# A change to a kernel

A Trainium2 kernel in Tile. Each change is traced through the code before it is run; then its result is given, and at the end why.

## The inputs

The reference program's inputs, by name, type and shape:

~~~text
L0_attn_hidden_states: float32 [16, 512, 256]
L0_attn_W_in: float32 [256, 1024]
L0_attn_conv_w: float32 [4, 512]
L0_attn_conv_b: float32 [512]
L0_attn_W_x: float32 [512, 48]
L0_attn_W_dt: float32 [16, 512]
L0_attn_b_dt: float32 [512]
L0_attn_A_log: float32 [512, 16]
L0_attn_D: float32 [512]
L0_attn_W_out: float32 [512, 256]
L0_ffn_w_gate: float32 [704, 256]
L0_ffn_w_up: float32 [704, 256]
L0_ffn_w_down: float32 [256, 704]
L1_attn_Wq: float32 [256, 256]
L1_attn_bq: float32 [256]
L1_attn_Wk: float32 [256, 256]
L1_attn_bk: float32 [256]
L1_attn_Wv: float32 [256, 256]
L1_attn_bv: float32 [256]
L1_attn_Wo: float32 [256, 256]
L1_attn_bo: float32 [256]
L1_ffn_base_w: float32 [256, 256]
L1_ffn_base_b: float32 [256]
L1_ffn_lora_A: float32 [256, 8]
L1_ffn_lora_B: float32 [8, 8, 256]
L1_ffn_router_w: float32 [8, 256]
L1_ffn_router_b: float32 [8]
~~~

## The kernel

This version passes the check below. Parts that the changes do not touch are left out, as marked.

~~~python
from contextlib import ExitStack
import concourse.bass as bass
import concourse.tile as tile
from concourse import mybir
from concourse._compat import with_exitstack
from concourse.masks import make_identity
F32 = mybir.dt.float32
BF16 = mybir.dt.bfloat16
AF = mybir.ActivationFunctionType
ALU = mybir.AluOpType
AX = mybir.AxisListType
PSUM = bass.MemoryType.PSUM
P = 128
NB, SEQ, D = 16, 512, 256
NC4 = SEQ // P
KD = D // P
DFF = 704
KF = 6
BLK = 16
DI = 512
NDC = DI // P
NS = 16
DTR = 16
DCONV = 4
NH, HD = 16, 16
NE, NR = 8, 8
NX = NE * NR + 1
EPS = 1e-5
MASKED = -1e30
# ... lines 30 to 61 left out
):
    nc = tc.nc
    const = ctx.enter_context(tc.tile_pool(name="const", bufs=1))
    ident = const.tile([P, P], F32, name="ident")
    make_identity(nc, ident)
    ones = const.tile([1, P], F32, name="ones")
    nc.gpsimd.memset(ones, 1.0)
    eps = const.tile([P, 1], F32, name="eps")
    nc.gpsimd.memset(eps, EPS)
    xs = []
    for b in range(NB):
        xb = const.tile([P, NC4, D], F32, name=f"x{b}", tag=f"x{b}")
        xs.append(xb)
    def load_x(b):
        nc.sync.dma_start(out=xs[b], in_=hidden[b].rearrange("(c p) d -> p c d", p=P))
    def store_x(b):
        nc.sync.dma_start(out=out[b].rearrange("(c p) d -> p c d", p=P), in_=xs[b])
    def layernorm(b):
        x = xs[b]
        st = lnp.tile([P, NC4, 6], F32, name="st", tag="st")
        mv = lnp.tile([P, NC4, 2], F32, name="mv", tag="mv")
# ... lines 83 to 85 left out
        sd = lnp.tile([P, NC4], F32, name="sd", tag="sd")
        nc.scalar.activation(sd, mv[:, :, 1], AF.Sqrt, bias=eps)
        rs = lnp.tile([P, NC4], F32, name="rs", tag="rs")
        nc.vector.reciprocal(rs, sd)
        xh = lnp.tile([P, NC4, D], F32, name="xh", tag="xw")
        for c in range(NC4):
            nc.vector.tensor_scalar(
                xh[:, c, :], x[:, c, :], mv[:, c, 0:1], rs[:, c : c + 1],
                op0=ALU.subtract, op1=ALU.mult,
            )
        return xh
    def transpose_seq(xh, dst, psum_pool, tag, order=lambda ins: ins):
        for k in range(KD):
            pt = psum_pool.tile([P, SEQ], F32, name="pt", tag=tag)
            for c in range(NC4):
                order(nc.tensor.transpose(
                    pt[:, c * P : (c + 1) * P], xh[:, c, k * P : (k + 1) * P], ident
                ))
            nc.scalar.copy(dst[:, k, :], pt)
    BIG = float(2 ** 22)
    def quantise(pool, src, dst, n):
# ... lines 107 to 109 left out
        ns = pool.tile([P, nb], F32, name="ns", tag="q_ns")
# ... lines 111 to 114 left out
        ri = pool.tile([P, nb], F32, name="ri", tag="q_ri")
        nc.vector.reciprocal(ri, ns)
        nc.vector.tensor_scalar(ri, ri, 2.0 ** -24 - 1.0, None, op0=ALU.mult)
        v = pool.tile([P, n], F32, name="v", tag="q_v")
        v3 = v.rearrange("p (n k) -> p n k", k=BLK)
        nc.vector.tensor_tensor(
            v3, s3, ri.unsqueeze(2).to_broadcast([P, nb, BLK]), op=ALU.mult
        )
        c = pool.tile([P, n], F32, name="c", tag="q_c")
        nc.scalar.activation(c, v, AF.Abs, scale=BIG)
        yield
        nc.vector.scalar_tensor_tensor(v, c, 1.5 * BIG, v, op0=ALU.max, op1=ALU.add)
        nc.vector.scalar_tensor_tensor(v, c, 1.5 * BIG, v, op0=ALU.max, op1=ALU.subtract)
        nc.vector.tensor_tensor(
            d3, v3, ns.unsqueeze(2).to_broadcast([P, nb, BLK]), op=ALU.mult
        )
    def ffn_weights(wpool):
        wgT = wpool.tile([P, KD, DFF], F32, name="wgT")
        wuT = wpool.tile([P, KD, DFF], F32, name="wuT")
        wdT = wpool.tile([P, KF, D], F32, name="wdT")
        nc.vector.memset(wdT[64:, KF - 1, :], 0.0)
        with tc.tile_pool(name="wq", bufs=1) as wq, tc.tile_pool(
            name="wq_ps", bufs=2, space=PSUM
        ) as wps:
            nfull = DFF // P
            rest = DFF - nfull * P
            for src, dst in ((w_gate, wgT), (w_up, wuT)):
                raw = wq.tile([P, KF, D], F32, name="raw", tag="raw", bufs=2)
# ... lines 143 to 148 left out
                q = wq.tile([P, KF, D], F32, name="q", tag="q", bufs=2)
# ... lines 150 to 154 left out
                for k in range(KD):
                    for c0, c1 in ((0, 4), (4, KF)):
                        pt = wps.tile([P, 4, P], F32, name="pt", tag="pt")
# ... lines 158 to 166 left out
            raw = wq.tile([P, KD, DFF], F32, name="rawd", tag="raw", bufs=2)
            nc.sync.dma_start(out=raw, in_=w_down.rearrange("(c p) k -> p c k", p=P))
            q = wq.tile([P, KD, DFF], F32, name="qd", tag="q", bufs=2)
# ... lines 170 to 174 left out
            for f in range(KF):
                fw = min(P, DFF - f * P)
                pt = wps.tile([P, 4, P], F32, name="pt", tag="pt")
# ... lines 178 to 185 left out
    def ffn_phase(weights, first):
        wgT, wuT, wdT = weights
        HF = DFF // 2
        with tc.tile_pool(name="f", bufs=2) as fp, tc.tile_pool(
            name="f_ps", bufs=2, space=PSUM
        ) as ps:
            xTs, hs, hqs = {}, {}, {}
            def make_x(b):
                xh = layernorm(b)
                xq = fp.tile([P, NC4, D], F32, name="xq", tag="xq")
                yield from quantise(
                    fp, xh.rearrange("p c d -> p (c d)"),
                    xq.rearrange("p c d -> p (c d)"), NC4 * D,
                )
                yield
                xT = fp.tile([P, KD, SEQ], F32, name="xT", tag="xT")
                transpose_seq(xq, xT, ps, "tr")
                xTs[b] = xT
            def make_h(b, pair, j):
                xT, h = xTs[b], hs[b, pair]
                c = pair * 2 + j
                for half in range(2):
                    cols = slice(half * HF, (half + 1) * HF)
                    g = ps.tile([P, HF], F32, name="g", tag="g")
                    u = ps.tile([P, HF], F32, name="u", tag="u")
# ... lines 211 to 216 left out
                    sl = fp.tile([P, HF], F32, name="sl", tag="sl", bufs=3)
                    nc.scalar.activation(sl, g, AF.Silu)
                    nc.vector.tensor_tensor(h[:, j, cols], sl, u, op=ALU.mult)
            def quantise_h(b, pair):
                h = hs.pop((b, pair))
                hq = fp.tile([P, 2, DFF], F32, name="hq", tag="hq")
                hqs[b, pair] = hq
                yield from quantise(
                    fp, h.rearrange("p c f -> p (c f)"),
                    hq.rearrange("p c f -> p (c f)"), 2 * DFF,
                )
            def make_o(b, pair, j):
                hq = hqs[b, pair]
                c = pair * 2 + j
                hT = fp.tile([P, KF, P], F32, name="hT", tag="hT")
                for f0, f1 in ((0, 4), (4, KF)):
                    pt = ps.tile([P, 4, P], F32, name="pt", tag="tr")
# ... lines 234 to 243 left out
                o = ps.tile([P, D], F32, name="o", tag="o")
# ... lines 245 to 254 left out
            if first:
                for b in range(min(3, NB)):
                    load_x(b)
            for _ in make_x(0):
                pass
            units = [(b, pair) for b in range(NB) for pair in range(2)]
            ahead = iter(())
            for n in range(len(units) + 2):
                H = units[n] if n < len(units) else None
                Q = units[n - 1] if 0 <= n - 1 < len(units) else None
                O = units[n - 2] if n >= 2 else None
                if H and H[1] == 0:
                    if first and H[0] + 3 < NB:
                        load_x(H[0] + 3)
                    ahead = make_x(H[0] + 1) if H[0] + 1 < NB else iter(())
                quant = quantise_h(*Q) if Q else iter(())
                if H:
                    hs[H] = fp.tile([P, 2, DFF], F32, name="h", tag="h")
                    make_h(*H, 0)
                next(quant, None)
                if O:
                    make_o(*O, 0)
                next(ahead, None)
                if H:
                    make_h(*H, 1)
                next(quant, None)
                if O:
                    make_o(*O, 1)
                    del hqs[O]
                next(ahead, None)
    def mamba_phase():
        with tc.tile_pool(name="mw", bufs=1) as mw, tc.tile_pool(
            name="m1", bufs=1
        ) as m1, tc.tile_pool(name="m2", bufs=2) as m2, tc.tile_pool(
            name="m_y", bufs=1, space=PSUM
        ) as ps_y, tc.tile_pool(name="m_da", bufs=4, space=PSUM) as ps_da, tc.tile_pool(
            name="m_ps", bufs=2, space=PSUM
        ) as ps, tc.tile_pool(name="m_d", bufs=2, space=bass.MemoryType.DRAM) as md:
            def act(out, in_, func, **kw):
                return tc.keep_in_program_order(nc.scalar.activation(out, in_, func, **kw))
            w_in = mw.tile([P, KD, 2 * DI], F32, name="w_in")
            nc.sync.dma_start(out=w_in, in_=W_in.rearrange("(k p) f -> p k f", p=P))
            w_x = mw.tile([P, NDC, P], F32, name="w_x")
# ... lines 298 to 304 left out
            w_dt = mw.tile([P, DI], F32, name="w_dt")
            nc.vector.memset(w_dt, 0.0)
            nc.sync.dma_start(out=w_dt[:DTR, :], in_=W_dt)
            w_out = mw.tile([P, NDC, D], F32, name="w_out")
            nc.sync.dma_start(out=w_out, in_=W_out.rearrange("(c p) f -> p c f", p=P))
            cw = mw.tile([P, NDC, DCONV], F32, name="cw")
            nc.sync.dma_start(out=cw, in_=conv_wT.rearrange("(c p) k -> p c k", p=P))
            a_neg = mw.tile([P, NDC, NS], F32, name="a_neg")
            nc.sync.dma_start(out=a_neg, in_=A_log.rearrange("(c p) n -> p c n", p=P))
            act(a_neg, a_neg, AF.Exp)
            nc.vector.tensor_scalar(a_neg, a_neg, -1.0, None, op0=ALU.mult)
            vecs = {}
            for name, src in (("cb", conv_b), ("bdt", b_dt), ("dsk", D_skip)):
                t = mw.tile([P, NDC], F32, name=name)
                nc.sync.dma_start(out=t, in_=src.rearrange("(c p) -> p c", p=P))
                vecs[name] = t
            dskd = mw.tile([P, NDC, P], F32, name="dskd")
            cwd = mw.tile([P, NDC, DCONV, P], F32, name="cwd")
            for c in range(NDC):
                nc.vector.tensor_scalar(
                    dskd[:, c, :], ident, vecs["dsk"][:, c : c + 1], None, op0=ALU.mult
                )
                for k in range(DCONV):
                    nc.vector.tensor_scalar(
                        cwd[:, c, k, :], ident, cw[:, c, k : k + 1], None, op0=ALU.mult
                    )
            xps = []
            for i in range(2):
                xp = mw.tile([P, SEQ + DCONV - 1], F32, name=f"xp{i}")
                nc.gpsimd.memset(xp[:, : DCONV - 1], 0.0)
                xps.append(xp)
            state, xTs, zss, rows, norms, bds, xhs = {}, {}, {}, {}, {}, {}, {}
            def mm():
                return ps.tile([P, SEQ], F32, name="p", tag="mm")
            def in_proj(xT, f):
                p = mm()
                for k in range(KD):
                    nc.tensor.matmul(
                        p, lhsT=w_in[:, k, f * P : (f + 1) * P], rhs=xT[:, k, :],
                        start=(k == 0), stop=(k == KD - 1),
                    )
                return p
            def fetch(t):
                b, n = t // (2 * NS), t % NS
                if b < NB:
                    bc = m2.tile([P, 2, SEQ], F32, name="bc", tag="bc", bufs=4)
                    nc.sync.dma_start(
                        out=bc, in_=bds[b][n : n + 1].to_broadcast([P, 2, SEQ])
                    )
                    rows[t] = bc
            def stats(b):
                x = xs[b]
                st = m1.tile([P, NC4, 6], F32, name="st", tag="st")
                mv = m1.tile([P, NC4, 2], F32, name="mv", tag="mv", bufs=2)
                norms[b] = mv
                for c in range(NC4):
                    nc.vector.bn_stats(out=st[:, c, :], in_=x[:, c, :])
                    nc.vector.bn_aggr(out=mv[:, c, :], in_=st[:, c, :])
                    yield
            def log_var(b):
                r = m1.tile([P, NC4], F32, name="r", tag="r", bufs=2)
                act(r, norms[b][:, :, 1], AF.Ln, bias=eps)
                norms[b] = (norms[b], r)
            def norm_scale(b):
                mv, r = norms[b]
                act(r, r, AF.Exp, scale=-0.5)
                v = m1.tile([P, NC4], F32, name="v", tag="v")
                g = m1.tile([P, NC4], F32, name="g", tag="g")
                nm = m1.tile([P, NC4], F32, name="nm", tag="nm", bufs=2)
                nc.gpsimd.tensor_scalar(v, mv[:, :, 1], EPS, None, op0=ALU.add)
                nc.gpsimd.tensor_tensor(g, r, r, op=ALU.mult)
                nc.gpsimd.tensor_tensor(g, g, v, op=ALU.mult)
                nc.gpsimd.tensor_scalar(g, g, -0.5, 1.5, op0=ALU.mult, op1=ALU.add)
                nc.gpsimd.tensor_tensor(r, r, g, op=ALU.mult)
                nc.gpsimd.tensor_tensor(nm, mv[:, :, 0], r, op=ALU.mult)
                nc.gpsimd.tensor_scalar(nm, nm, -1.0, None, op0=ALU.mult)
                norms[b] = (r, nm)
            def normalise(b, c0):
                if c0 == 0:
                    xhs[b] = m1.tile([P, NC4, D], F32, name="xh", tag="xw")
                r, nm = norms[b]
                for c in (c0, c0 + 1):
                    act(
                        xhs[b][:, c, :], xs[b][:, c, :], AF.Identity,
                        bias=nm[:, c : c + 1], scale=r[:, c : c + 1],
                    )
            def prepare(b):
                xh = xhs.pop(b)
                xT = m1.tile([P, KD, SEQ], F32, name="xT", tag="xT")
                def turn(k):
                    p = mm()
                    for c in range(NC4):
                        nc.tensor.transpose(
                            p[:, c * P : (c + 1) * P], xh[:, c, k * P : (k + 1) * P], ident
                        )
                    return p
                p0 = turn(0)
                yield
                act(xT[:, 0, :], p0, AF.Copy)
                p1 = turn(1)
                yield
                act(xT[:, 1, :], p1, AF.Copy)
                if b:
                    act(zss[b - 1], zss[b - 1], AF.Silu)
                yield
                us = [
                    m2.tile([P, 2, SEQ], F32, name="u", tag="u", bufs=3) for _ in range(2)
                ]
                def taps(c, half, p):
                    for k in (2 * half, 2 * half + 1):
                        nc.tensor.matmul(
                            p, lhsT=cwd[:, c, k, :], rhs=xps[c % 2][:, k : k + SEQ],
                            start=(k == 0), stop=(k == DCONV - 1),
                        )
                def to_xp(c, p):
                    act(xps[c % 2][:, DCONV - 1 :], p, AF.Copy)
                def to_u(c, p):
                    act(
                        us[c // 2][:, c % 2, :], p, AF.Identity,
                        bias=vecs["cb"][:, c : c + 1],
                    )
                p0 = in_proj(xT, 0)
                yield
                to_xp(0, p0)
                p1 = in_proj(xT, 1)
                yield
                to_xp(1, p1)
                for c in range(NDC):
                    q = mm()
                    taps(c, 0, q)
                    yield
                    taps(c, 1, q)
                    yield
                    to_u(c, q)
                    if c < 2:
                        p = in_proj(xT, c + 2)
                        yield
                        to_xp(c + 2, p)
                for h in range(2):
                    act(us[h], us[h], AF.Silu)
                o = b >= 2 and out_half(b - 2, 0)
                for _ in range(2):
                    next(o, None) if o else None
                    yield
                if o:
                    next(o, None)
                p = mm()
                for c in range(NDC):
                    nc.tensor.matmul(
                        p, lhsT=w_x[:, c, :], rhs=us[c // 2][:, c % 2, :],
                        start=(c == 0), stop=(c == NDC - 1),
                    )
                    if c == 1:
                        yield
                yield
                proj = m1.tile([P, SEQ], F32, name="proj", tag="proj")
                act(proj, p, AF.Copy)
                bd = md.tile([NS, 2, SEQ], F32, name="bd", tag="bd")
                for i in range(2):
# ... lines 464 to 468 left out
                for h in range(2):
                    dts.append(m2.tile([P, 2, SEQ], F32, name="dt", tag="dt", bufs=3))
                    es.append(m2.tile([P, 2, SEQ], F32, name="dtu", tag="dtu", bufs=3))
                def low(c):
                    p = mm()
                    nc.tensor.matmul(
                        p, lhsT=w_dt[:, c * P : (c + 1) * P], rhs=proj,
                        start=True, stop=True,
                    )
                    return p
                def split(c, p):
                    bdt = vecs["bdt"][:, c : c + 1]
                    act(dts[c // 2][:, c % 2, :], p, AF.Relu, bias=bdt)
                    act(es[c // 2][:, c % 2, :], p, AF.Abs, bias=bdt)
                p = low(0)
                yield
                split(0, p)
                p, q = low(1), low(2)
                yield
                split(1, p)
                split(2, q)
                p = low(3)
                yield
                split(3, p)
                for h in range(2):
                    act(es[h], es[h], AF.Exp, scale=-1.0)
                o = b >= 2 and out_half(b - 2, 1)
                if o:
                    next(o)
                yield
                if o:
                    next(o, None)
                p = in_proj(xT, NDC)
                lgs = []
                for h in range(2):
                    lg = m2.tile([P, 2, SEQ], F32, name="lg", tag="lg")
                    act(lg, es[h], AF.Ln, bias=1.0)
                    lgs.append(lg)
                if b + 1 < NB:
                    log_var(b + 1)
                    norm_scale(b + 1)
                state[b] = (us, dts, es)
                t = tail(b, 0, lgs)
                next(t)
                yield
                if o:
                    next(o, None)
                zs = m2.tile([P, NDC, SEQ], F32, name="zs", tag="zs")
                zss[b] = zs
                for c in range(NDC):
                    act(zs[:, c, :], p, AF.Copy)
                    if c < NDC - 1:
                        p = in_proj(xT, NDC + c + 1)
                    next(t, None)
                    yield
                if b + 1 < NB:
                    normalise(b + 1, 0)
                next(t, None)
                yield
                if b + 1 < NB:
                    normalise(b + 1, 2)
                for _ in t:
                    pass
                tails[b] = tail(b, 1, lgs)
            def tail(b, h, lgs):
                us, dts, es = state[b]
                dt, e, lg, u = dts[h], es[h], lgs[h], us[h]
                w = m1.tile([P, 2, SEQ], F32, name="w", tag="xw")
                act(w, e, AF.Identity, bias=1.0)
                nc.vector.scalar_tensor_tensor(
                    lg, w, 1.0, lg, op0=ALU.is_gt, op1=ALU.mult
                )
                nc.vector.scalar_tensor_tensor(
                    w, w, 1.0, e, op0=ALU.subtract, op1=ALU.subtract
                )
                yield
                for c in range(2):
                    nc.gpsimd.tensor_tensor(
                        lg[:, c, :], lg[:, c, :], w[:, c, :], op=ALU.subtract
                    )
                    yield
                    nc.gpsimd.tensor_tensor(
                        dt[:, c, :], dt[:, c, :], lg[:, c, :], op=ALU.add
                    )
                    yield
                    nc.gpsimd.tensor_tensor(e[:, c, :], dt[:, c, :], u[:, c, :], op=ALU.mult)
                    yield
            def finish_mult(b, half, y):
                cs = slice(2 * half, 2 * half + 2)
                zs = zss[b]
                nc.vector.tensor_tensor(zs[:, cs, :], zs[:, cs, :], y, op=ALU.mult)
            def out_half(b, half):
                zs = zss[b]
                o = ps.tile([P, 2, D], F32, name="o", tag="mm")
                for j in range(2):
                    t = 2 * half + j
                    for c in range(NDC):
                        nc.tensor.matmul(
                            o[:, j, :], lhsT=zs[:, c, t * P : (t + 1) * P],
                            rhs=w_out[:, c, :], start=(c == 0), stop=(c == NDC - 1),
                        )
                    yield
                xc = xs[b][:, 2 * half : 2 * half + 2, :]
                nc.vector.tensor_tensor(xc, xc, o, op=ALU.add)
                if half:
                    del zss[b]
            def close():
                for _ in range(2):
                    yield
                act(zss[NB - 1], zss[NB - 1], AF.Silu)
                for half in range(2):
                    for _ in range(8):
                        yield
                    for _ in out_half(NB - 2, half):
                        yield
            ys, tails = {}, {}
            def weigh(b, half, n, h, bc):
                if n == 0:
                    if ys:
                        (key, y), = ys.items()
                        finish_mult(*key, y)
                        ys.clear()
                    ys[b, half] = ps_y.tile([P, 2, SEQ], F32, name="y", tag="y")
                y = ys[b, half]
                nc.vector.tensor_tensor(
                    h, h, bc[:, 1:2, :].to_broadcast([P, 2, SEQ]), op=ALU.mult
                )
                for j in range(2):
                    if n == 0:
                        nc.tensor.matmul(
                            y[:, j, :], lhsT=dskd[:, 2 * half + j, :],
                            rhs=state[b][0][half][:, j, :], start=True, stop=False,
                        )
                    nc.tensor.matmul(
                        y[:, j, :], lhsT=ident, rhs=h[:, j, :],
                        start=False, stop=(n == NS - 1),
                    )
# ... lines 606 to 608 left out
            norm_scale(0)
            normalise(0, 0)
            normalise(0, 2)
            for _ in stats(1):
                pass
# ... lines 614 to 617 left out
            late = None
            for t in range(2 * NS * NB):
                b, half, n = t // (2 * NS), t // NS % 2, t % NS
                if n == 0 and half == 0:
                    ahead = prepare(b + 1) if b + 1 < NB else close()
                    stat = stats(b + 2) if b + 2 < NB else iter(())
                fetch(t + 2)
                bc = rows.pop(t)
                _, dts, dtus = state[b]
                bx = m2.tile([P, 2, SEQ], F32, name="bx", tag="bx")
                nc.gpsimd.tensor_tensor(
                    bx, dtus[half], bc[:, 0:1, :].to_broadcast([P, 2, SEQ]), op=ALU.mult
                )
                h = m2.tile([P, 2, SEQ], F32, name="h", tag="h", bufs=4)
                for j in range(2):
                    c = 2 * half + j
                    da = ps_da.tile([P, SEQ], F32, name="da", tag="da")
                    act(da, dts[half][:, j, :], AF.Exp, scale=a_neg[:, c, n : n + 1])
                    nc.vector.tensor_tensor_scan(
                        h[:, j, :], da, bx[:, j, :], 0.0, op0=ALU.mult, op1=ALU.add
                    )
                if half == 0 and n < 7:
                    next(tails[b], None)
                if half == 1 and n < NC4:
                    next(stat, None)
                next(ahead, None)
                if late:
                    weigh(*late)
                late = (b, half, n, h, bc)
                if half == 1 and n == NS - 1:
                    for _ in ahead:
                        pass
            weigh(*late)
            finish_mult(NB - 1, 1, ys.pop((NB - 1, 1)))
            for half in range(2):
                for _ in out_half(NB - 1, half):
                    pass
    def lora_weights(wpool):
        W = D + NE + NR
        wx = wpool.tile([P, KD, W], F32, name="lw_x")
# ... lines 658 to 667 left out
        lb = wpool.tile([NX, D], F32, name="lw_B")
# ... lines 669 to 673 left out
        br = wpool.tile([P, NE + NR], F32, name="lw_br")
        nc.vector.memset(br, 0.0)
        nc.sync.dma_start(out=br[:, :NE], in_=router_b.unsqueeze(0).to_broadcast([P, NE]))
        return wx, lb, br
    def lora_phase(weights, last):
        wx, lb, br = weights
        W = D + NE + NR
        with tc.tile_pool(name="l", bufs=2) as lp, tc.tile_pool(
            name="l_b", bufs=2, space=PSUM
        ) as ps_b, tc.tile_pool(name="l_ps", bufs=2, space=PSUM) as ps:
            xhs, xTs, copies = {}, {}, []
            cbs = []
            for i in range(3):
                cb = lp.tile([P, NC4, NX], F32, name=f"cb{i}", tag=f"cb{i}", bufs=1)
                nc.gpsimd.memset(cb[:, :, NE * NR :], 1.0)
                cbs.append(cb)
            def norm(b):
                x = xs[b]
                st = lp.tile([P, NC4, 6], F32, name="st", tag="st")
                mv = lp.tile([P, NC4, 2], F32, name="mv", tag="mv")
# ... lines 694 to 696 left out
                sd = lp.tile([P, NC4], F32, name="sd", tag="sd")
                nc.scalar.activation(sd, mv[:, :, 1], AF.Sqrt, bias=eps)
                rs = lp.tile([P, NC4], F32, name="rs", tag="rs")
                nc.vector.reciprocal(rs, sd)
                nm = lp.tile([P, NC4], F32, name="nm", tag="nm")
# ... lines 702 to 704 left out
                xh = lp.tile([P, NC4, D], F32, name="xh", tag="xw")
                for c in range(NC4):
                    nc.scalar.activation(
                        xh[:, c, :], x[:, c, :], AF.Identity,
                        bias=nm[:, c : c + 1], scale=rs[:, c : c + 1],
                    )
                xhs[b] = xh
            def turn(b):
                xT = lp.tile([P, KD, SEQ], F32, name="xT", tag="xT")
                transpose_seq(xhs.pop(b), xT, ps, "tr")
                xTs[b] = xT
            def base(b):
                xT = xTs.pop(b)
                s = lp.tile([P, NC4, NE + NR], F32, name="s", tag="s")
                for half in range(2):
                    o = ps_b.tile([P, 2, SEQ], F32, name="ob", tag="ob")
                    for j in range(2):
                        c = 2 * half + j
                        for k in range(KD):
                            nc.tensor.matmul(
                                o[:, j, :W], lhsT=xT[:, k, c * P : (c + 1) * P],
                                rhs=wx[:, k, :], start=(k == 0), stop=(k == KD - 1),
                            )
                    nc.vector.tensor_tensor(
                        s[:, 2 * half : 2 * half + 2, :], o[:, :, D:W],
                        br.unsqueeze(1).to_broadcast([P, 2, NE + NR]), op=ALU.add,
                    )
                    xc = xs[b][:, 2 * half : 2 * half + 2, :]
                    nc.vector.tensor_tensor(xc, xc, o[:, :, :D], op=ALU.add)
                lg, mid = s[:, :, :NE], s[:, :, NE:]
                mx = lp.tile([P, NC4], F32, name="mx", tag="mx")
                nc.vector.tensor_reduce(mx, lg, axis=AX.X, op=ALU.max)
                ex = lp.tile([P, NC4, NE], F32, name="ex", tag="ex")
                nc.vector.tensor_tensor(
                    ex, lg, mx.unsqueeze(2).to_broadcast([P, NC4, NE]), op=ALU.subtract
                )
                nc.scalar.activation(ex, ex, AF.Exp)
                nc.vector.tensor_reduce(mx, ex, axis=AX.X, op=ALU.add)
                nc.vector.reciprocal(mx, mx)
                gt = lp.tile([P, NC4, NE], BF16, name="gt", tag="gt")
                nc.vector.tensor_tensor(
                    gt, ex, mx.unsqueeze(2).to_broadcast([P, NC4, NE]), op=ALU.mult
                )
                cb = cbs[b % 3]
                nc.vector.tensor_tensor(
                    cb[:, :, : NE * NR].rearrange("p c (e r) -> p c e r", e=NE),
                    gt.unsqueeze(3).to_broadcast([P, NC4, NE, NR]),
                    mid.unsqueeze(2).to_broadcast([P, NC4, NE, NR]), op=ALU.mult,
                )
            def experts(b):
                cb = cbs[b % 3]
                pt = ps.tile([P, SEQ], F32, name="ct", tag="tr")
# ... lines 757 to 760 left out
                cT = lp.tile([NX, SEQ], F32, name="cT", tag="cT")
                copies.append(nc.scalar.copy(cT, pt[:NX, :]))
                for half in range(2):
                    o = ps.tile([P, 2, D], F32, name="o", tag="o")
# ... lines 765 to 784 left out
    def attn_phase(behind):
        RS, RM = HD, HD + 1
        NJ = NH // 4
        HV = HD + 1
        VW = NH * HV + 16
        EOFF = (0, 512, 1024, 896)
        EW = 1280
        PEAK = (((3, 0),), ((2, 0),), ((1, 0), (0, 2 * P)))
        WEIGH = ((0,), (1,), (2, 3))
        with tc.tile_pool(name="aw", bufs=1) as aw, tc.tile_pool(
            name="a", bufs=2
        ) as ap, tc.tile_pool(name="a_s", bufs=1, space=PSUM) as ps_s, tc.tile_pool(
            name="a_ps", bufs=2, space=PSUM
        ) as ps:
            wp = {}
            for name, w in (("q", Wq), ("k", Wk), ("v", Wv), ("o", Wo)):
                t = aw.tile([P, KD, D], F32, name=f"w{name}")
                nc.sync.dma_start(out=t, in_=w.rearrange("(k p) f -> p k f", p=P))
                wp[name] = t
            bvb = aw.tile([P, D], F32, name="bvb")
            nc.sync.dma_start(out=bvb, in_=bv.unsqueeze(0).to_broadcast([P, D]))
            bob = aw.tile([P, D], F32, name="bob")
            nc.sync.dma_start(out=bob, in_=bo.unsqueeze(0).to_broadcast([P, D]))
            bq_t = aw.tile([P, KD], F32, name="bq_t")
            nc.sync.dma_start(out=bq_t, in_=bq.rearrange("(k p) -> p k", p=P))
            nc.vector.tensor_scalar(bq_t, bq_t, 0.25, None, op0=ALU.mult)
            bk_t = aw.tile([P, KD], F32, name="bk_t")
            nc.sync.dma_start(out=bk_t, in_=bk.rearrange("(k p) -> p k", p=P))
            prow = aw.tile([P, 1], F32, name="prow")
# ... lines 814 to 820 left out
            is_s = aw.tile([P, 1], F32, name="is_s")
            nc.vector.tensor_scalar(is_s, prow, float(RS), None, op0=ALU.is_equal)
            neg_m = aw.tile([P, 1], F32, name="neg_m")
# ... lines 824 to 826 left out
            slope = aw.tile([P, NJ], F32, name="slope")
# ... lines 828 to 833 left out
            pos = aw.tile([P, SEQ], F32, name="pos")
# ... lines 835 to 839 left out
            for i in range(2):
                for j in range(NJ):
                    q = aw.tile([P, SEQ], F32, name=f"q{i}{j}")
# ... lines 843 to 846 left out
                    k = aw.tile([P, SEQ], F32, name=f"k{i}{j}")
# ... lines 848 to 852 left out
            def at(b, j):
                return (b % 2) * NJ + j
            id16 = aw.tile([P, P], BF16, name="id16")
            nc.vector.tensor_copy(id16, ident)
            mask = aw.tile([P, 2, P], BF16, name="mask")
# ... lines 858 to 863 left out
            mask_k = aw.tile([P, 2, P], BF16, name="mask_k")
# ... lines 865 to 871 left out
            for r in range(3):
                if r < 2:
                    mx = aw.tile([P, NC4, 4, 32], F32, name=f"mx{r}")
                    nc.gpsimd.memset(mx, 0.0)
                    mxs.append(mx)
                va = aw.tile([P, NC4, VW], F32, name=f"va{r}")
                nc.gpsimd.memset(va, 1.0)
                vas.append(va)
            def matmul(out, **kw):
                tc.keep_in_program_order(nc.tensor.matmul(out, **kw))
            def transpose(out, in_):
                tc.keep_in_program_order(nc.tensor.transpose(out, in_, ident))
            def project(b):
                x = xs[b]
                st = ap.tile([P, NC4, 6], F32, name="st", tag="st")
                mv = ap.tile([P, NC4, 2], F32, name="mv", tag="mv")
# ... lines 888 to 890 left out
                v = ap.tile([P, NC4], F32, name="v", tag="v")
                g = ap.tile([P, NC4], F32, name="g", tag="g")
                rs = ap.tile([P, NC4], F32, name="rs", tag="rs")
# ... lines 894 to 905 left out
                xh = ap.tile([P, NC4, D], F32, name="xh", tag="xh", bufs=1)
# ... lines 907 to 915 left out
                xT = ap.tile([P, KD, SEQ], F32, name="xT", tag="xT", bufs=1)
                for k in range(KD):
                    p = ps.tile([P, SEQ], F32, name="p", tag="mm")
# ... lines 919 to 924 left out
                for m in range(KD):
                    for name, ring in (("q", qs), ("k", ks)):
                        p = ps.tile([P, SEQ], F32, name="p", tag="mm")
# ... lines 928 to 934 left out
                        r = ap.tile([P, SEQ], F32, name=f"{name}u", tag=f"{name}u")
# ... lines 936 to 950 left out
                for half in range(2):
                    p = ps.tile([P, 2, D], F32, name="p", tag="mm")
# ... lines 953 to 999 left out
            def peak_rows(b, j):
                mx = mxs[(b * NJ + j) % 2]
                p = ps.tile([P, SEQ], F32, name="p", tag="mm")
                for t in range(NC4):
                    transpose(
                        p[:, t * P : (t + 1) * P],
                        mx[:, t, :, :].rearrange("p i e -> p (i e)"),
                    )
                q = ap.tile([P, SEQ], F32, name="qm", tag="qm", bufs=2)
                nc.vector.tensor_tensor(q, qs[at(b, j)], p, op=ALU.add)
                qms[b, j] = q
# ... lines 1011 to 1039 left out
            def apply(b, j, eT, o):
                va = vas[b % 3]
                for c in range(NC4):
                    for i in range(4):
                        h = 4 * j + i
                        matmul(
                            o[32 * i : 32 * i + 32, c * P :],
                            lhsT=va[:, c, h * HV : h * HV + 32],
                            rhs=eT[:, i, EOFF[c] : EOFF[c] + SEQ - c * P],
                            start=(c == 0), stop=(c == NC4 - 1),
                        )
            def divide(j, o, os):
                oT = ap.tile([P, SEQ], F32, name="oT", tag="oT")
                nc.scalar.copy(oT, o)
                yield 0, False
                p = ps.tile([P, NC4, 4, 32], F32, name="p", tag="mm")
# ... lines 1056 to 1060 left out
                ri = ap.tile([P, NC4, 4], F32, name="ri", tag="ri")
# ... lines 1062 to 1068 left out
            def close(b, os):
                oT = ap.tile([P, KD, SEQ], F32, name="oTk", tag="oTk", bufs=1)
                for k in range(KD):
                    p = ps.tile([P, SEQ], F32, name="p", tag="mm")
                    for t in range(NC4):
                        transpose(
                            p[:, t * P : (t + 1) * P], os[:, t, k * P : (k + 1) * P]
                        )
                    nc.scalar.copy(oT[:, k, :], p)
                    yield 2, False
                for half in range(2):
                    r = ps.tile([P, 2, D], F32, name="r", tag="mm")
                    for c in range(2):
                        t = 2 * half + c
                        for k in range(KD):
                            matmul(
                                r[:, c, :], lhsT=oT[:, k, t * P : (t + 1) * P],
                                rhs=wp["o"][:, k, :], start=(k == 0), stop=(k == KD - 1),
                            )
                        if c == 0:
                            yield 3, True
                    xc = xs[b][:, 2 * half : 2 * half + 2, :]
                    nc.vector.tensor_tensor(xc, xc, r, op=ALU.add)
                    yield 3, False
# ... lines 1093 to 1126 left out
            for u in range(len(units) + 2):
                A = units[u] if u < len(units) else None
                C = units[u - 1] if 0 <= u - 1 < len(units) else None
# ... lines 1130 to 1135 left out
                for n, (part, pair) in enumerate(steps):
                    W = C if n else Dn
                    wpart, wpair = steps[n - 1]
                    turns = []
                    if A:
                        sp = ps_s.tile([P, 2, SEQ], F32, name="s", tag="sp", bufs=2)
                        turns.append(peak_score(*A, part, pair, sp))
                    if W:
                        sw = ps_s.tile([P, 2, SEQ], F32, name="s", tag="sw")
# ... lines 1145 to 1151 left out
                    if n == 0:
                        if C:
                            peak_rows(*C)
                            eTs[C] = ap.tile([P, 4, EW], F32, name="eT", tag="eT")
                        if Dn:
                            if Dn[1] == 0:
                                oss[Dn[0]] = ap.tile([P, NC4, D], F32, name="os", tag="os")
                            o = ps.tile([P, SEQ], F32, name="o", tag="mm")
# ... lines 1160 to 1168 left out
    fd = ctx.enter_context(
        tc.tile_pool(name="fd", bufs=1, space=bass.MemoryType.DRAM)
    )
    kept = []
    with tc.tile_pool(name="fw", bufs=1) as fw, tc.tile_pool(name="ln", bufs=2) as lnp:
        weights = ffn_weights(fw)
        for i, w in enumerate(weights):
            d = fd.tile([P, w.shape[1], w.shape[2]], F32, name=f"wd{i}")
# ... lines 1177 to 1180 left out
    with tc.tile_pool(name="fw2", bufs=1) as fw, tc.tile_pool(
        name="ln2", bufs=2
    ) as lnp:
        weights = []
        for i, d in enumerate(kept):
            w = fw.tile([P, d.shape[1], d.shape[2]], F32, name=f"wk{i}")
# ... lines 1187 to 1189 left out
    lw = ctx.enter_context(tc.tile_pool(name="lw", bufs=1))
# ... lines 1191 to 1194 left out
_INS = [
# ... lines 1196 to 1223 left out
_TRANSPOSED = {"L0_attn_conv_w", "L1_ffn_base_w", "L1_ffn_router_w"}
_OUTS = [((NB, SEQ, D), "float32")]
def kernel(**inputs):
# ... lines 1227 to 1233 left out
    for name in _INS:
# ... lines 1235 to 1237 left out
        args.append(
            nc.dram_tensor(
# ... lines 1240 to 1242 left out
    for i, (shape, dtype) in enumerate(_OUTS):
        dt = _mybir.dt.from_np(_np.dtype(dtype))
        args.append(nc.dram_tensor(f"out_{i}_dram", shape, dt, kind="ExternalOutput").ap())
# ... lines 1246 to 1251 left out
~~~

## The check

Each version is built for the chip and then run in the instruction-level simulator with its race detector on. The run must end, and the outputs must be finite and agree with the reference within bounds. A version can fail by a data race, a semaphore race, a deadlock, NaN or inf, wrong values, a read of memory that it has not written, or a refusal by the build. The simulator fills memory that was never written with NaN and refuses most reads of bytes that still belong to an earlier tile. Tile gives a tile its slot at its first write; tiles of one tag take their slots in the order in which the code first writes them, while other ready work may be reordered; a deadlock over slots is found when the kernel is built.

## Change 1, to the kernel above

~~~diff
--- before.py
+++ after.py
@@ -87,7 +87,7 @@
         nc.scalar.activation(sd, mv[:, :, 1], AF.Sqrt, bias=eps)
         rs = lnp.tile([P, NC4], F32, name="rs", tag="rs")
         nc.vector.reciprocal(rs, sd)
-        xh = lnp.tile([P, NC4, D], F32, name="xh", tag="xw")
+        xh = lnp.tile([P, NC4, D], F32, name="xh", tag="xh")
         for c in range(NC4):
             nc.vector.tensor_scalar(
                 xh[:, c, :], x[:, c, :], mv[:, c, 0:1], rs[:, c : c + 1],
@@ -287,9 +287,9 @@
             name="m1", bufs=1
         ) as m1, tc.tile_pool(name="m2", bufs=2) as m2, tc.tile_pool(
             name="m_y", bufs=1, space=PSUM
-        ) as ps_y, tc.tile_pool(name="m_da", bufs=4, space=PSUM) as ps_da, tc.tile_pool(
-            name="m_ps", bufs=2, space=PSUM
-        ) as ps, tc.tile_pool(name="m_d", bufs=2, space=bass.MemoryType.DRAM) as md:
+        ) as ps_y, tc.tile_pool(name="m_h", bufs=1, space=PSUM) as ps_h, tc.tile_pool(
+            name="m_da", bufs=3, space=PSUM
+        ) as ps_da, tc.tile_pool(name="m_ps", bufs=1, space=PSUM) as ps, tc.tile_pool(name="m_d", bufs=2, space=bass.MemoryType.DRAM) as md:
             def act(out, in_, func, **kw):
                 return tc.keep_in_program_order(nc.scalar.activation(out, in_, func, **kw))
             w_in = mw.tile([P, KD, 2 * DI], F32, name="w_in")
@@ -389,6 +389,7 @@
                         bias=nm[:, c : c + 1], scale=r[:, c : c + 1],
                     )
             def prepare(b):
+                back = tails.pop(b - 1, iter(()))
                 xh = xhs.pop(b)
                 xT = m1.tile([P, KD, SEQ], F32, name="xT", tag="xT")
                 def turn(k):
@@ -398,65 +399,64 @@
                             p[:, c * P : (c + 1) * P], xh[:, c, k * P : (k + 1) * P], ident
                         )
                     return p
-                p0 = turn(0)
+                p = turn(0)
                 yield
-                act(xT[:, 0, :], p0, AF.Copy)
-                p1 = turn(1)
+                act(xT[:, 0, :], p, AF.Copy)
+                next(back, None)
+                p = turn(1)
                 yield
-                act(xT[:, 1, :], p1, AF.Copy)
+                act(xT[:, 1, :], p, AF.Copy)
+                next(back, None)
                 if b:
                     act(zss[b - 1], zss[b - 1], AF.Silu)
                 yield
                 us = [
                     m2.tile([P, 2, SEQ], F32, name="u", tag="u", bufs=3) for _ in range(2)
                 ]
-                def taps(c, half, p):
+                def taps(c, half, q):
                     for k in (2 * half, 2 * half + 1):
                         nc.tensor.matmul(
-                            p, lhsT=cwd[:, c, k, :], rhs=xps[c % 2][:, k : k + SEQ],
+                            q, lhsT=cwd[:, c, k, :], rhs=xps[c % 2][:, k : k + SEQ],
                             start=(k == 0), stop=(k == DCONV - 1),
                         )
                 def to_xp(c, p):
                     act(xps[c % 2][:, DCONV - 1 :], p, AF.Copy)
-                def to_u(c, p):
+                for c in range(2):
+                    next(back, None)
+                    p = in_proj(xT, c)
+                    yield
+                    to_xp(c, p)
+                for c in range(NDC):
+                    next(back, None)
+                    p = mm()
+                    taps(c, 0, p)
+                    yield
+                    next(back, None)
+                    taps(c, 1, p)
+                    yield
                     act(
                         us[c // 2][:, c % 2, :], p, AF.Identity,
                         bias=vecs["cb"][:, c : c + 1],
                     )
-                p0 = in_proj(xT, 0)
-                yield
-                to_xp(0, p0)
-                p1 = in_proj(xT, 1)
-                yield
-                to_xp(1, p1)
-                for c in range(NDC):
-                    q = mm()
-                    taps(c, 0, q)
-                    yield
-                    taps(c, 1, q)
-                    yield
-                    to_u(c, q)
                     if c < 2:
                         p = in_proj(xT, c + 2)
                         yield
                         to_xp(c + 2, p)
                 for h in range(2):
                     act(us[h], us[h], AF.Silu)
-                o = b >= 2 and out_half(b - 2, 0)
+                o = out_half(b - 2, 0) if b >= 2 else iter(())
                 for _ in range(2):
-                    next(o, None) if o else None
+                    next(o, None)
                     yield
-                if o:
-                    next(o, None)
+                next(o, None)
                 p = mm()
                 for c in range(NDC):
                     nc.tensor.matmul(
                         p, lhsT=w_x[:, c, :], rhs=us[c // 2][:, c % 2, :],
                         start=(c == 0), stop=(c == NDC - 1),
                     )
-                    if c == 1:
+                    if c % 2:
                         yield
-                yield
                 proj = m1.tile([P, SEQ], F32, name="proj", tag="proj")
                 act(proj, p, AF.Copy)
                 bd = md.tile([NS, 2, SEQ], F32, name="bd", tag="bd")
@@ -469,36 +469,22 @@
                 for h in range(2):
                     dts.append(m2.tile([P, 2, SEQ], F32, name="dt", tag="dt", bufs=3))
                     es.append(m2.tile([P, 2, SEQ], F32, name="dtu", tag="dtu", bufs=3))
-                def low(c):
+                for c in range(NDC):
                     p = mm()
                     nc.tensor.matmul(
                         p, lhsT=w_dt[:, c * P : (c + 1) * P], rhs=proj,
                         start=True, stop=True,
                     )
-                    return p
-                def split(c, p):
+                    yield
                     bdt = vecs["bdt"][:, c : c + 1]
                     act(dts[c // 2][:, c % 2, :], p, AF.Relu, bias=bdt)
                     act(es[c // 2][:, c % 2, :], p, AF.Abs, bias=bdt)
-                p = low(0)
-                yield
-                split(0, p)
-                p, q = low(1), low(2)
-                yield
-                split(1, p)
-                split(2, q)
-                p = low(3)
-                yield
-                split(3, p)
                 for h in range(2):
                     act(es[h], es[h], AF.Exp, scale=-1.0)
-                o = b >= 2 and out_half(b - 2, 1)
-                if o:
-                    next(o)
+                o = out_half(b - 2, 1) if b >= 2 else iter(())
+                next(o, None)
                 yield
-                if o:
-                    next(o, None)
-                p = in_proj(xT, NDC)
+                next(o, None)
                 lgs = []
                 for h in range(2):
                     lg = m2.tile([P, 2, SEQ], F32, name="lg", tag="lg")
@@ -507,44 +493,45 @@
                 if b + 1 < NB:
                     log_var(b + 1)
                     norm_scale(b + 1)
+                yield
+                next(o, None)
                 state[b] = (us, dts, es)
                 t = tail(b, 0, lgs)
-                next(t)
-                yield
-                if o:
-                    next(o, None)
                 zs = m2.tile([P, NDC, SEQ], F32, name="zs", tag="zs")
                 zss[b] = zs
                 for c in range(NDC):
+                    next(t, None)
+                    p = in_proj(xT, NDC + c)
+                    yield
                     act(zs[:, c, :], p, AF.Copy)
-                    if c < NDC - 1:
-                        p = in_proj(xT, NDC + c + 1)
+                for c0 in (0, 2):
                     next(t, None)
-                    yield
-                if b + 1 < NB:
-                    normalise(b + 1, 0)
-                next(t, None)
-                yield
-                if b + 1 < NB:
-                    normalise(b + 1, 2)
+                    if b + 1 < NB:
+                        normalise(b + 1, c0)
+                    if c0 == 0:
+                        yield
                 for _ in t:
                     pass
                 tails[b] = tail(b, 1, lgs)
             def tail(b, h, lgs):
                 us, dts, es = state[b]
                 dt, e, lg, u = dts[h], es[h], lgs[h], us[h]
-                w = m1.tile([P, 2, SEQ], F32, name="w", tag="xw")
-                act(w, e, AF.Identity, bias=1.0)
-                nc.vector.scalar_tensor_tensor(
-                    lg, w, 1.0, lg, op0=ALU.is_gt, op1=ALU.mult
-                )
-                nc.vector.scalar_tensor_tensor(
-                    w, w, 1.0, e, op0=ALU.subtract, op1=ALU.subtract
-                )
+                def rest(c):
+                    w = mm()
+                    act(w, e[:, c, :], AF.Identity, bias=1.0)
+                    nc.vector.scalar_tensor_tensor(
+                        lg[:, c, :], w, 1.0, lg[:, c, :], op0=ALU.is_gt, op1=ALU.mult
+                    )
+                    nc.vector.scalar_tensor_tensor(
+                        e[:, c, :], w, 1.0, e[:, c, :],
+                        op0=ALU.subtract, op1=ALU.subtract,
+                    )
+                rest(0)
                 yield
+                rest(1)
                 for c in range(2):
                     nc.gpsimd.tensor_tensor(
-                        lg[:, c, :], lg[:, c, :], w[:, c, :], op=ALU.subtract
+                        lg[:, c, :], lg[:, c, :], e[:, c, :], op=ALU.subtract
                     )
                     yield
                     nc.gpsimd.tensor_tensor(
@@ -573,11 +560,12 @@
                 if half:
                     del zss[b]
             def close():
-                for _ in range(2):
+                back = tails.pop(NB - 1)
+                act(zss[NB - 1], zss[NB - 1], AF.Silu)
+                for _ in back:
                     yield
-                act(zss[NB - 1], zss[NB - 1], AF.Silu)
                 for half in range(2):
-                    for _ in range(8):
+                    for _ in range(6):
                         yield
                     for _ in out_half(NB - 2, half):
                         yield
@@ -590,8 +578,9 @@
                         ys.clear()
                     ys[b, half] = ps_y.tile([P, 2, SEQ], F32, name="y", tag="y")
                 y = ys[b, half]
+                g = m2.tile([P, 2, SEQ], F32, name="g", tag="g", bufs=4)
                 nc.vector.tensor_tensor(
-                    h, h, bc[:, 1:2, :].to_broadcast([P, 2, SEQ]), op=ALU.mult
+                    g, h, bc[:, 1:2, :].to_broadcast([P, 2, SEQ]), op=ALU.mult
                 )
                 for j in range(2):
                     if n == 0:
@@ -600,7 +589,7 @@
                             rhs=state[b][0][half][:, j, :], start=True, stop=False,
                         )
                     nc.tensor.matmul(
-                        y[:, j, :], lhsT=ident, rhs=h[:, j, :],
+                        y[:, j, :], lhsT=ident, rhs=g[:, j, :],
                         start=False, stop=(n == NS - 1),
                     )
             for _ in stats(0):
@@ -615,7 +604,6 @@
                 pass
             for t in range(2):
                 fetch(t)
-            late = None
             for t in range(2 * NS * NB):
                 b, half, n = t // (2 * NS), t // NS % 2, t % NS
                 if n == 0 and half == 0:
@@ -628,7 +616,7 @@
                 nc.gpsimd.tensor_tensor(
                     bx, dtus[half], bc[:, 0:1, :].to_broadcast([P, 2, SEQ]), op=ALU.mult
                 )
-                h = m2.tile([P, 2, SEQ], F32, name="h", tag="h", bufs=4)
+                h = ps_h.tile([P, 2, SEQ], F32, name="h", tag="h")
                 for j in range(2):
                     c = 2 * half + j
                     da = ps_da.tile([P, SEQ], F32, name="da", tag="da")
@@ -636,18 +624,13 @@
                     nc.vector.tensor_tensor_scan(
                         h[:, j, :], da, bx[:, j, :], 0.0, op0=ALU.mult, op1=ALU.add
                     )
-                if half == 0 and n < 7:
-                    next(tails[b], None)
                 if half == 1 and n < NC4:
                     next(stat, None)
                 next(ahead, None)
-                if late:
-                    weigh(*late)
-                late = (b, half, n, h, bc)
+                weigh(b, half, n, h, bc)
                 if half == 1 and n == NS - 1:
                     for _ in ahead:
                         pass
-            weigh(*late)
             finish_mult(NB - 1, 1, ys.pop((NB - 1, 1)))
             for half in range(2):
                 for _ in out_half(NB - 1, half):
@@ -702,7 +685,7 @@
                 nc.vector.scalar_tensor_tensor(
                     nm, mv[:, :, 0], -1.0, rs, op0=ALU.mult, op1=ALU.mult
                 )
-                xh = lp.tile([P, NC4, D], F32, name="xh", tag="xw")
+                xh = lp.tile([P, NC4, D], F32, name="xh", tag="xh")
                 for c in range(NC4):
                     nc.scalar.activation(
                         xh[:, c, :], x[:, c, :], AF.Identity,
~~~

### Trace

**Step 1. The diff, hunk by hunk.**
- `layernorm`: the tag of `xh` in `lnp` goes from `xw` to `xh`, same shape, 4 KiB a partition.
- Pools: `m_da` 4 to 3 bufs, `m_ps` 2 to 1, new `ps_h` with 1 buf.
- `prepare`, first part: takes `back = tails.pop(b - 1, iter(()))` and steps it. Each `mm()` tile is used singly.
- `prepare`, `w_x` and `low`/`split`: a plain loop over c, one `p` at a time, with `o` as a generator or `iter(())`.
- `prepare`, z part: the early `in_proj(xT, NDC)` goes, and the steps of `t` move.
- `tail`: `w` becomes a [P, SEQ] `mm()` tile per c. The correction goes into `e` in place.
- `close`: drains `tails.pop(NB - 1)`, then waits 6 yields per half.
- `weigh`: a new SBUF tile `g`, 4 bufs, receives `h * bc` and feeds the PE.
- Main loop: `h` is in PSUM, `late` and `tails[b]` stepping go, and `weigh` runs in its own trip.
- `norm` in the lora phase: tag `xw` to `xh`.

**Step 2. PSUM banks and SBUF.** `y` is [P, 2, 512] fp32, 4 KiB, 2 banks. `h` takes 2 banks, `da` takes 3, and `mm` takes 1, the `o` tile [P, 2, 256] being exactly 2 KiB. The sum is 2+2+3+1 = 8 of 8 banks, so it fits. In SBUF `m2` loses `h` (4 × 4 KiB) and gains `g` (4 × 4 KiB). `xw` in `m1` keeps 4 KiB for `xh`. Growth is zero.

**Step 3. Operand rules.** `tensor_tensor_scan` writes fp32 `h` in PSUM and reads `da` from PSUM and `bx` from SBUF. In `rest`, `w` is PSUM, while `lg` and `e` are SBUF. In `weigh`, `h` is PSUM and `bc` is SBUF. The Trainium skill's "PSUM" page allows a VectorE instruction at most one tensor input from PSUM and asks for 4-byte writes; all three hold. Does GpSimd now touch PSUM? Its `tail` operations take `lg`, `e`, `dt` and `u`, and `bx` reads `dtus` and `bc`, all SBUF. It does not.

**Step 4. One `mm` slot: can a second tile be first written while the first still has a reader later in the code?** That would be a slot deadlock if that reader is held behind the second tile's write, as where ScalarE in program order does both. With one step per trip, the segments of `prepare(b+1)` during block b are:
- 0: `turn(0)`.
- 1: the copy reads p, `back` step 1 (`rest(0)`: `w` written by ACT, read twice by DVE), then `turn(1)`.
- 2: the copy, `back` step 2 (`rest(1)`, first GpSimd subtract), Silu.
- 3, 4: `back` steps 3 and 4 use no `mm`; `in_proj` 0 and 1, each read by `to_xp` before the next.
- 5 to 14: taps and `in_proj` for c = 0 to 3. `back` also steps between the two halves of `taps`, an open tile. At c=0 that is step 6, and only steps 1 and 2 call `mm()`. It closes.
- 15 to 17: `out_half(b-1, 0)` is stepped three times, its add being emitted before `p = mm()` for `w_x`.
- 17, 18: the four `w_x` matmuls, then `proj` reads p in 19.
- 19 to 22: `low` for c = 0 to 3, each read before the next.
- 23 to 25: `out_half(b-1, 1)` with three steps. Between them only `lg`, `log_var` and `norm_scale` appear. The removed `in_proj(xT, NDC)` would have collided here.
- 25 to 28: `next(t, None)`, `in_proj`, yield, `act(zs...)`. `rest(1)` in 26 follows the copy of z chunk 0.
- 29, 30: `normalise`, then `t` drained.

Every `mm` tile has its last reader in the code before the next first write. The last segment is 30, within 32 trips.

**Step 5. Is tail(b, 1) finished before half 1 needs it?** `e[:, 1]` is finished by step 7 of `back`. Steps 3 and 4 are in segments 3 and 4, steps 5 and 6 in 5 and 6, step 7 in segment 8. `bx` for half 1 begins at trip 16. For the last block, `close` reaches step 7 in trip 6. `tail(b, 0)` is drained inside `prepare(b)`. For b=0 the pop of key -1 gives the empty iterator. The driver of `prepare(0)` is in lines left out; the use of `state[0]` and `tails[0]` in the version before the change, which passes, requires it to be run to the end.

**Step 6. The rotating tags with the shifted yields.**
- `dt` and `dtu`, 3 bufs: `dt(b+1, 1)` takes the slot of `dt(b, 0)`, last read at trip 15. Its first write is at c=2, segment 22. No inversion.
- `u`, 3 bufs: `u(b+1, 1)` is first written in segment 13 and needs `u(b, 0)`, last read by `weigh(b, 0, 0)` in trip 0.
- `lg`, 2 bufs: new ones come in segment 24, after `back` ended in segment 9.
- `zs`, 2 bufs: `zs(b+1)` is first written in 26 and needs `zs(b-1)`, whose last matmul is emitted in 24.
- `bc`, 4 bufs: trips t, t+1, t+2 are live, fewer than before.
- `xh` in `m1`: read in segments 0 and 1, rewritten in 29.
- `mv`: `stats(b+2)` ends in trip 19, and `log_var(b+2)` is in segment 24.
- `bds[b+1]` is first used by `fetch` in trip 30; the left-out lines after `bd = md.tile` sit in segment 19.

**Step 7. `h`, `g`, `y` and `da`.** In trip t both scans write `h`, one bank each, and `weigh` reads both into `g`. The scan of t+1 waits for that read, which precedes it in the code. `da` has 3 slots and 2 per trip: the write of a fourth tile waits for an earlier scan, never a later one. Could ACT in program order block that scan? The scan needs only its `da`, its `bx` and the previous `h`, all earlier. `y` is one tile: at n=0 `finish_mult(*key, y)` is emitted before the new `start=True` matmul. `finish_mult(b, 0)` comes at trip 16, and Silu of `zs(b)` is at segment 2, or trip 0 in `close`.

**Step 8. Values.** Before, `w` became (w-1)-e and `lg` became lg·(w>1)-w. Now `e` holds (w-1)-e and `lg` subtracts `e`. The mask on `lg` reads `w` before that, and `e[:, c]` is later overwritten by dt·u. `rest(1)` reads only `e[:, 1, :]`, untouched by `rest(0)`. The arithmetic is the same. `g` replaces `h` in the matmul with the same product.

**Step 9. End of the loop.** `close` takes 7 + 6 + 2 + 6 + 2 = 23 yields, under 32. `finish_mult(14, 1)` is in trip 0, well before `out_half(14, 0)` in trip 13. After the loop `ys` holds (15, 1), `finish_mult` runs, then both `out_half(15, ...)`, one `o` at a time.

**Step 10. Tag renames.** `xh` in `lnp` and `lp` keeps the pools' two slots. Lines 83 to 85 and 694 to 696 are left out; no printed tile uses those tags otherwise.

**Step 11. Weighing.** No fault was found. The riskiest new access is `w = mm()` in `rest` on a single bank; it is closed by `act(xT[:, 0, :], p, AF.Copy)` standing before `next(back, None)`, and by the z copy standing before `next(t, None)`. The forecast is a pass, with the remaining doubt in the left-out lines.

Verdict before the run: it passes the check (chance of passing: 90 in 100).

### Result

The version passed the check. It also gave the right result on a Trainium2 chip.

## Why change 1 passed

A near version deadlocked:

~~~text
DeadlockException: Deadlock detected!
Tile y_4487 (needed by I-4490, InstMatmult from kernel.py::600) is waiting for a slot of tag 'y' (without tag= or offset=, a tile's tag is its name) of pool 'm_y' (bufs=1); all of that tag's slots are held by y_4177.
Tile bc_4210 (needed by I-4211, InstDMACopy from kernel.py::351) is waiting for a slot of tag 'bc' (without tag= or offset=, a tile's tag is its name) of pool 'm2' (bufs=4); all of that tag's slots are held by bc_4152, bc_4154, bc_4156, bc_4184.
Tile p_4119 (needed by I-4120, InstActivation from kernel.py::294) is waiting for a slot of tag 'mm' of pool 'm_ps' (bufs=1); all of that tag's slots are held by p_4099.
[cut]
~~~

From that version to this one (the hunks that bear on the fault; 3 others are left out):

~~~diff
--- before.py
+++ after.py
@@ -390,4 +390,5 @@
                     )
             def prepare(b):
+                back = tails.pop(b - 1, iter(()))
                 xh = xhs.pop(b)
                 xT = m1.tile([P, KD, SEQ], F32, name="xT", tag="xT")
@@ -399,10 +400,12 @@
                         )
                     return p
-                p0 = turn(0)
+                p = turn(0)
                 yield
-                act(xT[:, 0, :], p0, AF.Copy)
-                p1 = turn(1)
+                act(xT[:, 0, :], p, AF.Copy)
+                next(back, None)
+                p = turn(1)
                 yield
-                act(xT[:, 1, :], p1, AF.Copy)
+                act(xT[:, 1, :], p, AF.Copy)
+                next(back, None)
                 if b:
                     act(zss[b - 1], zss[b - 1], AF.Silu)
@@ -411,30 +414,29 @@
                     m2.tile([P, 2, SEQ], F32, name="u", tag="u", bufs=3) for _ in range(2)
                 ]
-                def taps(c, half, p):
+                def taps(c, half, q):
                     for k in (2 * half, 2 * half + 1):
                         nc.tensor.matmul(
-                            p, lhsT=cwd[:, c, k, :], rhs=xps[c % 2][:, k : k + SEQ],
+                            q, lhsT=cwd[:, c, k, :], rhs=xps[c % 2][:, k : k + SEQ],
                             start=(k == 0), stop=(k == DCONV - 1),
                         )
                 def to_xp(c, p):
                     act(xps[c % 2][:, DCONV - 1 :], p, AF.Copy)
-                def to_u(c, p):
+                for c in range(2):
+                    next(back, None)
+                    p = in_proj(xT, c)
+                    yield
+                    to_xp(c, p)
+                for c in range(NDC):
+                    next(back, None)
+                    p = mm()
+                    taps(c, 0, p)
+                    yield
+                    next(back, None)
+                    taps(c, 1, p)
+                    yield
                     act(
                         us[c // 2][:, c % 2, :], p, AF.Identity,
                         bias=vecs["cb"][:, c : c + 1],
                     )
-                p0 = in_proj(xT, 0)
-                yield
-                to_xp(0, p0)
-                p1 = in_proj(xT, 1)
-                yield
-                to_xp(1, p1)
-                for c in range(NDC):
-                    q = mm()
-                    taps(c, 0, q)
-                    yield
-                    taps(c, 1, q)
-                    yield
-                    to_u(c, q)
                     if c < 2:
                         p = in_proj(xT, c + 2)
@@ -476,25 +476,14 @@
                         start=True, stop=True,
                     )
-                    return p
-                def split(c, p):
+                    yield
                     bdt = vecs["bdt"][:, c : c + 1]
                     act(dts[c // 2][:, c % 2, :], p, AF.Relu, bias=bdt)
                     act(es[c // 2][:, c % 2, :], p, AF.Abs, bias=bdt)
-                p = low(0)
-                yield
-                split(0, p)
-                for c in range(1, NDC):
-                    p = low(c)
-                    yield
-                    split(c, p)
                 for h in range(2):
                     act(es[h], es[h], AF.Exp, scale=-1.0)
-                o = b >= 2 and out_half(b - 2, 1)
-                if o:
-                    next(o)
+                o = out_half(b - 2, 1) if b >= 2 else iter(())
+                next(o, None)
                 yield
-                if o:
-                    next(o, None)
-                p = in_proj(xT, NDC)
+                next(o, None)
                 lgs = []
                 for h in range(2):
@@ -505,24 +494,21 @@
                     log_var(b + 1)
                     norm_scale(b + 1)
+                yield
+                next(o, None)
                 state[b] = (us, dts, es)
                 t = tail(b, 0, lgs)
-                next(t)
-                yield
-                if o:
-                    next(o, None)
                 zs = m2.tile([P, NDC, SEQ], F32, name="zs", tag="zs")
                 zss[b] = zs
                 for c in range(NDC):
+                    next(t, None)
+                    p = in_proj(xT, NDC + c)
+                    yield
                     act(zs[:, c, :], p, AF.Copy)
-                    if c < NDC - 1:
-                        p = in_proj(xT, NDC + c + 1)
+                for c0 in (0, 2):
                     next(t, None)
-                    yield
-                if b + 1 < NB:
-                    normalise(b + 1, 0)
-                next(t, None)
-                yield
-                if b + 1 < NB:
-                    normalise(b + 1, 2)
+                    if b + 1 < NB:
+                        normalise(b + 1, c0)
+                    if c0 == 0:
+                        yield
                 for _ in t:
                     pass
@@ -575,9 +561,10 @@
                     del zss[b]
             def close():
-                for _ in range(2):
+                back = tails.pop(NB - 1)
+                act(zss[NB - 1], zss[NB - 1], AF.Silu)
+                for _ in back:
                     yield
-                act(zss[NB - 1], zss[NB - 1], AF.Silu)
                 for half in range(2):
-                    for _ in range(8):
+                    for _ in range(6):
                         yield
                     for _ in out_half(NB - 2, half):
@@ -638,6 +625,4 @@
                         h[:, j, :], da, bx[:, j, :], 0.0, op0=ALU.mult, op1=ALU.add
                     )
-                if half == 0 and n < 7:
-                    next(tails[b], None)
                 if half == 1 and n < NC4:
                     next(stat, None)
~~~

`m_ps` has one slot for tag `mm`, and `w = mm()` in `rest` shares it. Its first writer is `act`, which keeps ScalarE in program order. So the ScalarE read of an older `mm` tile must be emitted before `rest` is stepped.

The near version wrote `p = in_proj(xT, NDC)`, then the logarithms, `log_var`, `norm_scale` and `next(t)`. That last step's `act(w, ...)` needed the slot of `p`, while `act(zs[:, c, :], p, AF.Copy)`, which frees it, came later in the same order. The message shows it: p_4119, needed by an InstActivation, waits for p_4099. Only `w` is an `mm` tile first written by an activation. If each tile and instruction takes one id, p_4099, two matmuls, two `lg` tiles with two activations, `log_var` (2) and `norm_scale` (1+3+7) reach exactly 4119, so the pair is very likely this one. The `bc` and `y` waits are likely consequences.

This version runs `next(t, None)` before each `in_proj` and after the previous copy. It also moves `tails` stepping from the main loop to `back`, after `act(xT[:, 0, :], p, AF.Copy)`. The old placement would have put `rest(1)` between `turn(0)` and its copy, a second inversion (not run in isolation). The rule comes from the code and the message. The original kernel had two `mm` slots and kept `w` in SBUF.

The trace in hindsight. The forecast was right. Step 4 decided it: every `mm` tile has its last reader emitted before the next first write, and it named the removed `in_proj(xT, NDC)` as a collision. It placed that collision between the steps of `out_half`. The near message shows the same tile in the way of `w` instead, and the ids put it in `prepare(0)`, before the first `bc` tile, where `out_half` is not stepped. The recounts hold: 8 banks, segments 0 to 30, seven yields of `tail` with the seventh in segment 8, and 23 yields of `close`. Step 5 rested on the left-out driver of `prepare(0)`, step 6 on left-out lines after `bd`, and step 10 on left-out tags; the pass settles these doubts for the check, and the stated chip result shows the right output there too.

To carry over. When a PSUM tag drops to one slot and a new temporary joins it, check at each generator step that the previous tile's last reader is emitted before the temporary's first write, above all where one program-ordered engine does both.
